# A change to a kernel

A Trainium2 kernel in raw Bass. Each change is traced through the code before it is run; then its result is given, and at the end why.

## The inputs

The reference program's inputs, by name, type and shape:

~~~text
x: float32 [64, 64, 1024]
itok_B_3_7: int32 [64]
itok_B_4_50: int32 [64]
L0_cond_A: float32 [8, 1024, 16]
L0_cond_B: float32 [8, 16, 1024]
L0_ffn_W_base: float32 [1024, 1024]
L0_ffn_b_base: float32 [1024]
L0_ffn_lora_A: float32 [16, 8, 1024]
L0_ffn_lora_B: float32 [16, 1024, 8]
L0_ffn_router_W: float32 [16, 1024]
L0_ffn_router_b: float32 [16]
L0_ffn_domain_prior: float32 [16]
L0_ffn_active: int32 [4]
L1_cond_A: float32 [64, 1024, 16]
L1_cond_B: float32 [64, 16, 1024]
L1_ffn_W: float32 [1024, 1024]
L1_ffn_b: float32 [1024]
L1_ffn_A: float32 [4, 8, 1024]
L1_ffn_Bm: float32 [4, 1024, 8]
L1_ffn_Wr: float32 [4, 1024]
~~~

## The kernel

This version passes the check below. Parts that the changes do not touch are left out, as marked.

~~~python
from contextlib import ExitStack
import concourse.bass as bass
from concourse import mybir
F32 = mybir.dt.float32
F32R = mybir.dt.float32r
BF16 = mybir.dt.bfloat16
I32 = mybir.dt.int32
ALU = mybir.AluOpType
ACT = mybir.ActivationFunctionType
AX = mybir.AxisListType
P = 128
D = 1024
KT = D // P
SEQS = 64
LEN = 64
RANK = 16
GROUP = 8
STEPS = SEQS // GROUP
TOK = GROUP * LEN
HALF = TOK // 2
HSEQ = GROUP // 2
HR_ = HSEQ * RANK
ADAPT0 = 8
EXP = 4
ER = 8
LR = EXP * ER
FC = EXP * (ER + 1)
HC = P + LR + 2
CH = 4
KC = KT // CH
TT = TOK // P
SLOT = KT * RANK
PACK = KT * (2 * ER + 1) + 2
SLOTS = 2 * CH
POOL_CHUNKS = (2, 6)
POOL_LOADS = 4
WIDE = D + FC
WIDE_PARTS = ((slice(0, 384), 0), (slice(768, WIDE), 1), (slice(384, 768), 2))
F_PART = 1
F_AT = D - 768
QUARTERS = (2, 3, 0, 1)
EPS = 1e-12
L1ROWS = (slice(0, HR_), slice(HR_, P))
L0ROWS = (slice(HR_, P), slice(0, HR_))
E0ROWS = (slice(HR_, HR_ + LR), slice(0, LR))
E1ROWS = (slice(HR_ + LR, P), slice(LR, 2 * LR))
def two_layer_adapter_lora(nc, x_in, id0_row, all_ids, a0, b0_tab, ab1_tab, w0, w1, exp0, exp0_rows,
                           exp1_in, exp1_rows, bias, identity, marks, out):
    with ExitStack() as ctx:
        def sb(name, shape, dt=F32):
            return ctx.enter_context(nc.sbuf_tensor(name, shape, dt))
        def split(name, shape):
            return sb(name + "_hi", shape, F32R), sb(name + "_lo", shape, F32R)
        def sem(name):
            return ctx.enter_context(nc.semaphore(name))
        def bank(name):
            return ctx.enter_context(nc.psum_tensor(name, [P, 512], F32))
        xraw = [sb(f"xraw{i}", [P, KT, TOK]) for i in range(2)]
        slots = [t[:, KC * i:KC * (i + 1), :].rearrange("p k t -> p (k t)") for t in xraw for i in range(CH)]
        xs = split("xs", [P, KT, HALF])
        abraw = sb("abraw", [P, GROUP, 2, SLOT])
        b0raw = sb("b0raw", [P, GROUP, SLOT])
        bst = split("bst", [P, KT, 4, HR_])
        a1s = split("a1s", [P, KT, GROUP * RANK])
        w1s_hi = sb("w1s_hi", [P, KT, WIDE], F32R)
        w1s_at = nc.sbuf_base
        w1s = (w1s_hi, sb("w1s_lo", [P, KT, WIDE], F32R))
        w1_plain = nc.alloc_sbuf_tensor_at("w1_plain", [P, KT, WIDE], F32, offset=w1s_at)
        m0s = split("m0s", [P, D])
# ... lines 70 to 89 left out
        ident = sb("ident", [P, P])
        mark = sb("mark", [P, HALF + P], BF16)
        mask = mark[:, 0:HALF].rearrange("p (a t) -> p a t", a=1).to_broadcast([P, 2, HALF])
        adapter_of = mark[:, HALF:]
        idi = sb("idi", [P, 2, STEPS], I32)
        idf = sb("idf", [P, 2, STEPS])
# ... lines 96 to 99 left out
        hr_hi, hr_lo = hr[:, :, 0, :], hr[:, :, 1, :]
        exp1_hi, exp1_lo = (w[:, :, D:WIDE] for w in w1s)
        zs = hsb[:].rearrange("p a n -> p (a n)")[:, 0:TT * FC].rearrange("p (j e c) -> p j e c", j=TT, e=EXP)
        a0raw = b0raw[:].rearrange("p b n -> p (b n)")
        w0raw = slots
        m0f = rows_raw = k1_plain[:]
        w1raw = [w1_plain[:, k, 0:D] for k in range(KT)]
        exp0_raw = lp[:, 0:EXP * PACK].rearrange("p (e n) -> p e n", e=EXP)
        exp0_zl = exp0_raw[:, :, 0:KT * (ER + 1)].rearrange("p e (k c) -> p e k c", k=KT)
# ... lines 109 to 111 left out
        exp1_raw = cm[:, 0:KT * FC].rearrange("p (k c) -> p k c", c=FC)
        a0s = a1s
        w0s = w1s
        ps_p, ps_s, ps_z, ps_h, ps_t = (bank(n) for n in ("ps_p", "ps_s", "ps_z", "ps_h", "ps_t"))
        ps_d = [bank(f"ps_d{i}") for i in range(3)]
        ids_in, ident_in, marks_in, exp0_in, exp1_sem, rows_in, a0_in = (
            sem(n) for n in ("ids_in", "ident_in", "marks_in", "exp0_in", "exp1_in", "rows_in", "a0_in"))
        w0_in = [sem(f"w0_in{i}") for i in range(KT)]
        w1_in = [sem(f"w1_in{i}") for i in range(KT)]
        x_in_sem = [sem(f"x_in{i}") for i in range(CH)]
        x0_in = [sem(f"x0_in{i}") for i in range(CH)]
        gathered = sem("gathered")
        stored = [sem(f"stored{i}") for i in range(CH)]
        init_done = sem("init_done")
        a0_hi, a0_lo, small_hi, small_lo, rows_hi, rows_lo = (
            sem(n) for n in ("a0_hi", "a0_lo", "small_hi", "small_lo", "rows_hi", "rows_lo"))
        w0_hi, w0_lo, w0_used, w1_hi, w1_lo, w1_lo_pool = (
            sem(n) for n in ("w0_hi", "w0_lo", "w0_used", "w1_hi", "w1_lo", "w1_lo_pool"))
        m0_done, m0_hi, m0_copy, m0_lo, m0t_done, m0t_hi, m0t_lo = (
            sem(n) for n in ("m0_done", "m0_hi", "m0_copy", "m0_lo", "m0t_done", "m0t_hi", "m0t_lo"))
        bias_step, ln_done = sem("bias_step"), sem("ln_done")
        x_hi, x_lo, x_lo_dve, x_used = (sem(n) for n in ("x_hi", "x_lo", "x_lo_dve", "x_used"))
        b_hi, b_lo, a_hi, a_lo = (sem(n) for n in ("b_hi", "b_lo", "a_hi", "a_lo"))
        cm_done, c0_hi, c0_lo, sel_built, sel_done = (
            sem(n) for n in ("cm_done", "c0_hi", "c0_lo", "sel_built", "sel_done"))
        k1_hi, k1_lo, h_done, h_sum, h_copied, ht_done, ht_hi, ht_lo = (
            sem(n) for n in ("k1_hi", "k1_lo", "h_done", "h_sum", "h_copied", "ht_done", "ht_hi", "ht_lo"))
        m1_done, m1_hi, m1_lo, f1_lo = (sem(n) for n in ("m1_done", "m1_hi", "m1_lo", "f1_lo"))
        z_done, sm_step, exp_done, alpha_done, l_done, t_done, l_hi, l_lo = (
            sem(n) for n in ("z_done", "sm_step", "exp_done", "alpha_done", "l_done", "t_done", "l_hi", "l_lo"))
        z_sum, q_done, qm_done, c1_done, c1_hi, c1_lo = (
            sem(n) for n in ("z_sum", "q_done", "qm_done", "c1_done", "c1_hi", "c1_lo"))
        d_done, d_out = sem("d_done"), sem("d_out")
        block = ctx.enter_context(nc.Block())
        def steps(eng, body, apart=1):
            body(0, 0, False)
            with eng.Fori(0, (STEPS - 1 - apart) // 2) as turn:
                for u in range(2):
                    body(2 * turn + (u + 1), (u + 1) % 2, False)
            for g in range(STEPS - apart, STEPS):
                body(g, g % 2, g == STEPS - 1)
        def b_quarter(tensor, q):
            return tensor[:, :, q, :].rearrange("p k (b r) -> p b k r", b=HSEQ)
        def b_raw(q):
            seqs = slice(0, HSEQ) if q >= 2 else slice(HSEQ, GROUP)
            raw = abraw[:, seqs, 0, :] if q in (1, 2) else b0raw[:, seqs, :]
            return raw.rearrange("p b (k r) -> p b k r", k=KT)
        a_raw = abraw[:, :, 1, :].rearrange("p b (k r) -> p b k r", k=KT)
        def result_banks(last):
            return ps_d + [ps_p, ps_h] if last else ps_d
        def after_split(eng, k):
            if k in POOL_CHUNKS:
                eng.wait_ge(w1_lo_pool, POOL_CHUNKS.index(k) + 1)
            else:
                eng.wait_ge(w1_lo, k + 1 - sum(c < k for c in POOL_CHUNKS))
        def after_step(eng, signal, count):
            if not (isinstance(count, int) and count == 0):
                eng.wait_ge(signal, count)
        @block.sync
        def _(sp):
            def load_x(g, par, i):
                sp.dma_start(xraw[par][:, KC * i:KC * (i + 1), :],
                             x_in[bass.ds(g, 1), :, KC * i:KC * (i + 1), :]
                             .rearrange("a p k t -> p (a k) t")).then_inc(x_in_sem[i], 16)
            def values(first, count, limit):
                return nc.values_load_multi_w_load_instructions(
                    ids[0:1, bass.ds(first, count)], (mybir.EngineType.SP,), min_val=0, max_val=limit - 1)[1]
            def pick(g):
                return tuple(zip(values(g * GROUP, GROUP, ADAPT0), values(g * GROUP + SEQS, GROUP, SEQS)))
            def gather(picks, seqs):
                for b in seqs:
                    n0, n1 = picks[b]
                    sp.dma_start(b0raw[:, b, :],
                                 b0_tab[bass.ds(n0, 1)].rearrange("a p n -> p (a n)")).then_inc(gathered, 16)
                    sp.dma_start(abraw[:, b, :, :].rearrange("p a n -> p (a n)"),
                                 ab1_tab[bass.ds(n1, 1)].rearrange("a p n -> p (a n)")).then_inc(gathered, 16)
            sp.dma_start(ids[:], all_ids).then_inc(ids_in, 16)
            sp.dma_start(a0raw, a0).then_inc(a0_in, 16)
            for k in range(4):
                sp.dma_start(w0raw[k], w0[k]).then_inc(w0_in[k], 16)
            sp.wait_ge(ids_in, 16)
            experts = values(2 * SEQS, EXP, 16)
            for e, n in enumerate(experts):
                sp.dma_start(exp0_raw[:, e, :], exp0[bass.ds(n, 1)].rearrange("a p n -> p (a n)")
                             ).then_inc(exp0_in, 16)
            picks = pick(0)
            sp.wait_ge(a0_lo, 1)
            gather(picks, range(GROUP))
            for k in range(POOL_LOADS, KT):
                if k < KT - 1:
                    sp.wait_ge(w0_used, k + 1)
                else:
                    sp.wait_ge(m0_done, 1)
                sp.dma_start(w1raw[k], w1[k]).then_inc(w1_in[k], 16)
            sp.wait_ge(m0t_done, 1)
            for e, n in enumerate(experts):
                r0 = E0ROWS[0].start + e * ER
                sp.dma_start(rows_raw[r0:r0 + ER, :],
                             exp0_rows[bass.ds(n, 1)].rearrange("a r o -> (a r) o")).then_inc(rows_in, 16)
            sp.dma_start(rows_raw[E1ROWS[0], :], exp1_rows).then_inc(rows_in, 16)
            for i in range(CH):
                sp.wait_ge(w0_lo, CH + i + 1)
                load_x(1, 1, i)
            picks = pick(1)
            sp.wait_ge(b_lo, 4)
            sp.wait_ge(a_lo, 1)
            gather(picks, range(GROUP))
            def body(g, par, last):
                ahead = not (isinstance(g, int) and g >= STEPS - 2)
                if ahead:
                    picks = pick(g + 2)
                    sp.wait_ge(a_lo, g + 2)
                    gather(picks, range(GROUP))
                for i in range(CH):
                    sp.wait_ge(d_out, KT * g + KC * (i + 1))
                    sp.dma_start(out[bass.ds(g, 1), :, KC * i:KC * (i + 1), :]
                                 .rearrange("a p k t -> p (a k) t"),
                                 xraw[par][:, KC * i:KC * (i + 1), :]).then_inc(stored[i], 16)
                    if ahead and i > 0:
                        sp.wait_ge(stored[i - 1], 16 * g + 16)
                        load_x(g + 2, par, i - 1)
                if ahead:
                    sp.wait_ge(stored[CH - 1], 16 * g + 16)
                    load_x(g + 2, par, CH - 1)
            steps(sp, body, 3)
            for i in range(CH):
                sp.wait_ge(stored[i], 16 * STEPS)
        @block.tensor
        def _(pe):
            def product(acc, left, right, first=True, final=True):
                (lh, ll), (rh, rl) = left, right
                pe.matmul(acc, lh, rh, start=first, stop=False, skip_group_check=True)
                pe.matmul(acc, lh, rl, start=False, stop=False, skip_group_check=True)
                return pe.matmul(acc, ll, rh, start=False, stop=final, skip_group_check=True)
            def stacked(acc, high, low, right, first=True, final=True):
                n = right.shape[-1]
                pe.matmul(acc, high, right.rearrange("p a n -> p (a n)"), start=first, stop=False,
                          skip_group_check=True)
                return pe.matmul(acc[:, 0:n], low, right[:, 0, :], start=False, stop=final,
                                 skip_group_check=True)
            def part(pair, *index):
                return tuple(t[index] for t in pair)
            ALL = slice(None)
            def wide_product(n, adapters, weights, k):
                cols, at = WIDE_PARTS[n]
                return product(ps_d[at][:, 0:cols.stop - cols.start], part(adapters, ALL, k, ALL),
                               part(weights, ALL, k, cols), k == 0, k == KT - 1)
            def project(g, half):
                pe.wait_ge(b_lo, 4 * g + 2 * half + 2)
                if half == 0:
                    after_step(pe, cm_done, g)
                for kc in range(CH):
                    if half == 0:
                        pe.wait_ge(x_lo, 6 * g + kc + 1)
                    elif kc % 2 == 0:
                        pe.wait_ge(x_lo, 6 * g + CH + kc // 2 + 1)
                    else:
                        pe.wait_ge(x_lo_dve, 2 * g + kc // 2 + 1)
                    for k in range(KC * kc, KC * (kc + 1)):
                        cols = tuple(t[:, k, 2 - 2 * half:4 - 2 * half, :].rearrange("p a n -> p (a n)")
                                     for t in bst)
                        mm = product(ps_p[:, half * HALF:(half + 1) * HALF], cols, part(xs, ALL, k, ALL),
                                     k == 0, k == KT - 1)
                    mm.then_inc(x_used, 1)
            def stay_busy(count):
                for _ in range(count):
                    pe.matmul(ps_z[:], k2[0][:, 0:P], k2[1][:], start=True, stop=True, skip_group_check=True)
            pe.wait_ge(init_done, 1)
            stay_busy(18)
            pe.wait_ge(a0_lo, 1)
            for k in range(KT):
                pe.wait_ge(w0_lo, k + 1)
                for n in (0, 2):
                    mm = wide_product(n, a0s, w0s, k)
                if k == 4:
                    pe.wait_ge(small_lo, 1)
                for f in range(2 * (k - 4), 2 * (k - 3)) if k >= 4 else ():
                    wide_product(F_PART, a0s, w0s, f).then_inc(*((w0_used, 1) if f < KT - 1 else (m0_done, 1)))
            stay_busy(3)
            pe.wait_ge(ident_in, 16)
            def turn_m0(k):
                to = ps_s if k < KT // 2 else ps_t
                return pe.transpose(to[:, (k % 4) * P:(k % 4 + 1) * P], m0f[:, k * P:(k + 1) * P], ident[:])
            for n in range(3):
                pe.wait_ge(m0_copy, n + 1)
                for k in ((0, 1, 2), (6, 7), (3, 4, 5))[n]:
                    mm = turn_m0(k)
            mm.then_inc(m0t_done, 1)
            stay_busy(6)
            project(0, 0)
            project(0, 1)
            pe.wait_ge(m0t_lo, 2)
            pe.wait_ge(small_lo, 4)
            pe.wait_ge(init_done, 1)
            def body(g, par, last):
                after_step(pe, h_sum, 2 * g)
                for k in range(KT):
                    high, low = (t[:, k, 1:3, :].rearrange("p a n -> p (a n)") for t in bst)
                    mm = stacked(ps_h[:, 0:2 * HC], high, low, hr[:, k, :, :],
                                 k == 0, k == KT - 1)
                mm.then_inc(h_done, 1)
                pe.wait_ge(sel_built, 2 * g + 2)
                pe.wait_ge(c0_lo, g + 1)
                after_step(pe, c1_done, 2 * g)
                for half in range(2):
                    cols = slice(half * HALF, (half + 1) * HALF)
                    pe.matmul(ps_s[:, cols], sel[:, half, :], c0s[0][:, cols], start=True, stop=False,
                              skip_group_check=True)
                    mm = pe.matmul(ps_s[:, cols], sel[:, half, :], c0s[1][:, cols], start=False, stop=True,
                                   skip_group_check=True)
                mm.then_inc(sel_done, 1)
                def wide(n, chunks=range(KT)):
                    for k in chunks:
                        if isinstance(g, int) and g == 0 and n == 0:
                            if k > 1:
                                stay_busy(2)
                            after_split(pe, k)
                        mm = wide_product(n, a1s, w1s, k)
                    if k == KT - 1:
                        mm.then_inc(m1_done, 1)
                def route(layer, coefs, weights):
                    for j in range(TT):
                        if layer == 1 and j % 2 == 0:
                            pe.wait_ge(c1_lo, 2 * g + j // 2 + 1)
                        high, low = part(coefs, ALL, slice(j * P, (j + 1) * P))
                        mm = stacked(ps_z[:, j * 2 * FC:(j + 1) * 2 * FC], high, low,
                                     weights[:, j // 2, :, :] if layer else weights[:])
                    mm.then_inc(z_done, 1)
                def turn():
                    for j in range(TT):
                        at = j * P + (j // 2) * HR_
                        mm = pe.transpose(ps_t[:, j * P:(j + 1) * P], lp[:, at:at + P], ident[:])
                    mm.then_inc(t_done, 1)
                pe.wait_ge(a_lo, g + 1)
                after_step(pe, d_out, KT * g)
                wide(0)
# ... lines 348 to 363 left out
                for half in range(2):
                    cols = slice(half * HALF, (half + 1) * HALF)
                    mm = product(ps_s[:, cols], part(hls, ALL, half, ALL), part(k2, ALL, cols), False, True)
                mm.then_inc(q_done, 1)
                banks = result_banks(last)
                def from_layer0(m):
                    product(banks[m % len(banks)][:], part(m0s, ALL, slice(m * P, (m + 1) * P)), part(k1, ALL, ALL),
                            True, False)
                def start_results(tiles):
                    for m in tiles:
                        if m < 3:
                            pe.wait_ge(m1_lo, 6 * g + (4, 4, 6)[m])
                        from_layer0(m)
# ... lines 377 to 402 left out
        def _(act):
            def copy(dst, src):
                return act.activation(dst, src, ACT.Copy)
            def split_x(g, par, half, chunks=range(CH)):
                n = 2 * g + half
                for i in chunks:
                    if isinstance(g, int) and g == 0:
                        act.wait_ge(x0_in[i], 16)
                    else:
                        act.wait_ge(x_in_sem[i], 16 * g)
                    if not (isinstance(n, int) and n == 0):
                        act.wait_ge(x_used, CH * n + (i + 1 - CH))
                    copy(xs[0][:, KC * i:KC * (i + 1), :],
                         xraw[par][:, KC * i:KC * (i + 1), half * HALF:(half + 1) * HALF]).then_inc(x_hi, 1)
            def split_b(g):
                act.wait_ge(gathered, 16 * 2 * GROUP * (g + 1))
                for q in QUARTERS:
                    copy(b_quarter(bst[0], q), b_raw(q)).then_inc(b_hi, 1)
            def split_a(g):
                act.wait_ge(gathered, 16 * 2 * GROUP * (g + 1))
                copy(a1s[0][:].rearrange("p k (b r) -> p b k r", b=GROUP), a_raw).then_inc(a_hi, 1)
            def h_and_k1(g):
                act.wait_ge(h_sum, 2 * g + 2)
                copy(hsb[:, 1, HR_:HR_ + LR], hsb[:, 1, 0:LR]).then_inc(h_copied, 1)
                act.wait_ge(sel_done, g + 1)
                copy(k1[0][:], ps_s[:]).then_inc(k1_hi, 1)
            def c0_high(g):
                act.wait_ge(cm_done, g + 1)
                copy(c0s[0][:], cm[:]).then_inc(c0_hi, 1)
            act.wait_ge(a0_in, 16)
            copy(a0s[0][:].rearrange("p k n -> p (k n)"), a0raw).then_inc(a0_hi, 1)
            for k in range(KT):
# ... lines 435 to 439 left out
                act.wait_ge(w0_in[k], 16)
                copy(w0s[0][:, k, 0:D], w0raw[k]).then_inc(w0_hi, 1)
            act.wait_ge(bias_step, 1)
            act.activation(cb[:, 1, :], cb[:, 0, :], ACT.Ln).then_inc(ln_done, 1)
            def m0_high(n):
                cols, at = WIDE_PARTS[n]
                width = min(cols.stop, D) - cols.start
                to = slice(cols.start, cols.start + width)
                if n == F_PART:
                    copy(f0s[:, 0, :], ps_d[at][:, F_AT:F_AT + FC])
                copy(m0s[0][:, to], ps_d[at][:, 0:width]).then_inc(m0_hi, 1)
            split_x(0, 0, 0, range(CH))
            act.wait_ge(m0_done, 1)
            for n in range(3):
                act.wait_ge(m0_copy, n + 1)
                m0_high(n)
            split_b(0)
            act.wait_ge(m0t_done, 1)
            for h, src in enumerate((ps_s, ps_t)):
                copy(hr_hi[:, 4 * h:4 * h + 4, 0:P], src[:].rearrange("p (k n) -> p k n", n=P)
                     ).then_inc(m0t_hi, 1)
            for k in range(KT):
                act.wait_ge(w1_in[k], 16)
                copy(w1s[0][:, k, 0:D], w1raw[k]).then_inc(w1_hi, 1)
                if k == 0:
                    split_x(0, 0, 1, [0, 1])
                if k == 1:
                    split_x(0, 0, 1, [2, 3])
                if k == 2:
                    split_a(0)
                    act.wait_ge(exp1_sem, 32)
                    copy(exp1_hi, exp1_raw).then_inc(small_hi, 1)
                    copy(hr_hi[:, :, P + LR:P + LR + 1], bia[:, 0, :].rearrange("p (k a) -> p k a", a=1)
                         ).then_inc(small_hi, 1)
                if k == 5:
                    c0_high(0)
            def experts_high():
                act.wait_ge(rows_in, 16 * (EXP + 1))
                for half in range(2):
                    copy(m1x[0][L0ROWS[half], half, :], rows_raw[L0ROWS[0], :]).then_inc(rows_hi, 1)
            act.wait_ge(ln_done, 1)
            act.activation(ex[:, 0, :], cb[:, 1, :], ACT.Exp)
            experts_high()
            act.wait_ge(rows_lo, 2)
            h_and_k1(0)
            def body(g, par, last):
                first = isinstance(g, int) and g == 0
                if not first:
                    h_and_k1(g)
                if not last and not first:
                    split_b(g + 1)
                def wide_high(n):
                    cols, at = WIDE_PARTS[n]
                    width = min(cols.stop, D) - cols.start
                    act.wait_ge(m1_done, 3 * g + n + 1)
                    for half in range(2):
                        if n == F_PART:
                            copy(f1s[L1ROWS[half], half, 0, :], ps_d[at][L1ROWS[half], F_AT:F_AT + FC])
                        copy(m1x[0][L1ROWS[half], half, cols.start:cols.start + width],
                             ps_d[at][L1ROWS[half], 0:width]).then_inc(m1_hi, 1)
                def coef_high(layer):
                    act.wait_ge(t_done, 2 * g + layer + 1)
                    for half in range(2):
                        rows, cols = (E0ROWS, E1ROWS)[layer][half], slice(half * HALF, (half + 1) * HALF)
                        copy(k2[0][rows, cols], ps_t[rows, cols]).then_inc(l_hi, 1)
                def softmax_exp(layer):
                    act.wait_ge(sm_step, 9 * g + 4 * layer + 3)
                    act.activation(ex[:], lg[:], ACT.Exp).then_inc(exp_done, 1)
                wide_high(0)
                act.wait_ge(ht_done, g + 1)
                copy(hts[0][:], ps_t[:, 0:P]).then_inc(ht_hi, 1)
                for half in range(2):
                    rows = E0ROWS[half]
                    copy(hls[0][rows, half, :], ps_t[rows, P:2 * P]).then_inc(ht_hi, 1)
                if not last and not first:
                    split_x(g + 1, 1 - par, 0, [0, 1])
                softmax_exp(0)
                wide_high(1)
                coef_high(0)
                if first:
                    split_x(g + 1, 1 - par, 0, [0])
                    split_b(g + 1)
                    split_x(g + 1, 1 - par, 0, [1])
                if not last:
                    split_x(g + 1, 1 - par, 0, [2, 3])
                wide_high(2)
                if not last:
                    split_x(g + 1, 1 - par, 1, [0])
                act.wait_ge(c1_done, 2 * g + 1)
                for half in range(2):
                    cols = slice(half * HALF, (half + 1) * HALF)
                    if half == 1:
                        act.wait_ge(c1_done, 2 * g + 2)
                    copy(k2[0][L1ROWS[half], cols], cm[L1ROWS[half], cols]).then_inc(c1_hi, 1)
                if not last:
                    split_x(g + 1, 1 - par, 1, range(1, CH))
                softmax_exp(1)
                if not last:
                    split_a(g + 1)
                coef_high(1)
                if not last:
                    c0_high(g + 1)
            steps(act, body)
        @block.vector
        def _(dve):
            def low(dst, whole, high):
                return dve.tensor_tensor(dst, whole, high.bitcast(F32), ALU.subtract)
            def masked(g):
                dve.wait_ge(x_used, 2 * CH * (g + 1))
                dve.tensor_tensor(cm[:].rearrange("p (a t) -> p a t", a=2),
                                  ps_p[:].rearrange("p (a t) -> p a t", a=2), mask, ALU.mult).then_inc(cm_done, 1)
            def select(g):
                after_step(dve, sel_done, g)
                for half in range(2):
                    dve.tensor_scalar(sel[:, half, :], adapter_of, idf[:, half, bass.ds(g, 1)], None,
                                      ALU.is_equal).then_inc(sel_built, 1)
            def h_to_sbuf(g):
                whole = hsb[:].rearrange("p a n -> p (a n)")
                dve.wait_ge(h_done, g + 1)
                for half in range(2):
                    dve.tensor_reduce(whole[L1ROWS[half], 0:HC],
                                      ps_h[L1ROWS[1 - half], 0:2 * HC].rearrange("p (a n) -> p n a", a=2),
                                      AX.X, ALU.add).then_inc(h_sum, 1)
            def k1_low(g):
                dve.wait_ge(k1_hi, g + 1)
                low(k1[1][:], ps_s[:], k1[0][:]).then_inc(k1_lo, 1)
            def c0_low(g):
                dve.wait_ge(c0_hi, g + 1)
                low(c0s[1][:], cm[:], c0s[0][:]).then_inc(c0_lo, 1)
            def split_b(g):
                for n, q in enumerate(QUARTERS):
                    dve.wait_ge(b_hi, 4 * g + n + 1)
                    low(b_quarter(bst[1], q), b_raw(q), b_quarter(bst[0], q)).then_inc(b_lo, 1)
            def split_x_odd(g, par, chunks):
                for i in chunks:
                    dve.wait_ge(x_hi, 2 * CH * g + CH + i + 1)
                    low(xs[1][:, KC * i:KC * (i + 1), :], xraw[par][:, KC * i:KC * (i + 1), HALF:],
                        xs[0][:, KC * i:KC * (i + 1), :]).then_inc(x_lo_dve, 1)
            for t in (*hls, f1s, *k2):
                dve.memset(t[:].bitcast(F32), 0.0)
            dve.memset(hr[:, :, :, HC - 1:HC].bitcast(F32), 0.0)
            dve.memset(hsb[:, 1, :], 0.0).then_inc(init_done, 1)
            dve.wait_ge(a0_hi, 1)
            low(a0s[1][:].rearrange("p k n -> p (k n)"), a0raw, a0s[0][:].rearrange("p k n -> p (k n)")
                ).then_inc(a0_lo, 1)
            for k in range(KT):
                if k == 4:
                    dve.wait_ge(small_hi, 2)
                    dve.tensor_scalar(cb[:, 0, :], exp0_prior, EPS, None, ALU.add).then_inc(bias_step, 1)
                    low(exp0s[1].rearrange("p k (e c) -> p e k c", e=EXP), exp0_zl,
                        exp0s[0].rearrange("p k (e c) -> p e k c", e=EXP)).then_inc(small_lo, 1)
                    low(hr_lo[:, :, P:P + LR].rearrange("p k (e r) -> p e k r", e=EXP), exp0_cols,
                        hr_hi[:, :, P:P + LR].rearrange("p k (e r) -> p e k r", e=EXP)).then_inc(small_lo, 1)
                dve.wait_ge(w0_hi, k + 1)
                low(w0s[1][:, k, 0:D], w0raw[k], w0s[0][:, k, 0:D]).then_inc(w0_lo, 1)
            dve.wait_ge(m0_done, 1)
            for n in range(3):
                cols, at = WIDE_PARTS[n]
                width = min(cols.stop, D) - cols.start
                dve.tensor_copy(m0f[:, cols.start:cols.start + width], ps_d[at][:, 0:width]).then_inc(m0_copy, 1)
            split_b(0)
            for i, n in enumerate(range(3)):
                cols, at = WIDE_PARTS[n]
                width = min(cols.stop, D) - cols.start
                to = slice(cols.start, cols.start + width)
                dve.wait_ge(m0_hi, i + 1)
                if n == F_PART:
                    low(f0s[:, 1, :], ps_d[at][:, F_AT:F_AT + FC], f0s[:, 0, :])
                low(m0s[1][:, to], ps_d[at][:, 0:width], m0s[0][:, to]).then_inc(m0_lo, 1)
            for h, src in enumerate((ps_s, ps_t)):
                dve.wait_ge(m0t_hi, h + 1)
                low(hr_lo[:, 4 * h:4 * h + 4, 0:P], src[:].rearrange("p (k n) -> p k n", n=P),
                    hr_hi[:, 4 * h:4 * h + 4, 0:P]).then_inc(m0t_lo, 1)
            dve.wait_ge(marks_in, 32)
            dve.tensor_copy(idf[:], idi[:]).then_inc(bias_step, 1)
            for k in range(KT):
                if k not in POOL_CHUNKS:
                    dve.wait_ge(w1_hi, k + 1)
                    low(w1s[1][:, k, 0:D], w1raw[k], w1s[0][:, k, 0:D]).then_inc(w1_lo, 1)
                if k in (0, 1):
                    split_x_odd(0, 0, [2 * k + 1])
                if k == 2:
                    dve.wait_ge(small_hi, 4)
                    low(exp1_lo, exp1_raw, exp1_hi).then_inc(small_lo, 1)
                    low(hr_lo[:, :, P + LR:P + LR + 1], bia[:, 0, :].rearrange("p (k a) -> p k a", a=1),
                        hr_hi[:, :, P + LR:P + LR + 1]).then_inc(small_lo, 1)
                if k == 4:
                    dve.wait_ge(bias_step, 2)
                    dve.wait_ge(small_lo, 3)
                    masked(0)
                    select(0)
                if k == 5:
                    h_to_sbuf(0)
                    c0_low(0)
            def routing_constants():
                dve.tensor_tensor(bsum[:], bia[:, 0, :], bia[:, 1, :], ALU.add).then_inc(bias_step, 1)
                dve.wait_ge(ln_done, 1)
                dve.tensor_tensor(cb[:, 0, :], cb[:, 1, :], exp0_routerb, ALU.add).then_inc(bias_step, 1)
                dve.wait_ge(bias_step, 4)
                dve.memset(lp[:], 0.0).then_inc(init_done, 1)
                dve.wait_ge(init_done, 2)
            def experts_low():
                dve.wait_ge(rows_hi, 2)
                for half in range(2):
                    low(m1x[1][L0ROWS[half], half, :], rows_raw[L0ROWS[0], :], m1x[0][L0ROWS[0], 0, :]
                        ).then_inc(rows_lo, 1)
            experts_low()
            k1_low(0)
            def body(g, par, last):
                first = isinstance(g, int) and g == 0
                if not first:
                    h_to_sbuf(g)
                    k1_low(g)
                if not last and not first:
                    split_b(g + 1)
                def wide_low(n):
                    cols, at = WIDE_PARTS[n]
                    width = min(cols.stop, D) - cols.start
                    to = slice(cols.start, cols.start + width)
                    for half in range(2):
                        dve.wait_ge(m1_hi, 6 * g + 2 * n + half + 1)
                        low(m1x[1][L1ROWS[half], half, to], ps_d[at][L1ROWS[half], 0:width],
                            m1x[0][L1ROWS[half], half, to]).then_inc(m1_lo, 1)
                        if n == F_PART:
                            low(f1s[L1ROWS[half], half, 1, :], ps_d[at][L1ROWS[half], F_AT:F_AT + FC],
                                f1s[L1ROWS[half], half, 0, :]).then_inc(f1_lo, 1)
                def coef_low(layer):
                    for half in range(2):
                        rows, cols = (E0ROWS, E1ROWS)[layer][half], slice(half * HALF, (half + 1) * HALF)
                        dve.wait_ge(l_hi, 4 * g + 2 * layer + half + 1)
                        low(k2[1][rows, cols], ps_t[rows, cols], k2[0][rows, cols]).then_inc(l_lo, 1)
                def softmax(layer):
                    at = 9 * g + (4 if layer else 0)
                    dve.wait_ge(z_done, 2 * g + layer + 1)
                    dve.tensor_reduce(zs, ps_z[:, 0:TT * 2 * FC].rearrange("p (j a e c) -> p j e c a", j=TT,
# ... lines 675 to 720 left out
                for half in range(2):
                    cols = slice(half * HALF, (half + 1) * HALF)
                    dve.scalar_tensor_tensor(out=ps_s[:, cols], in0=ps_s[:, cols], scalar=hb,
                                             in1=mark[:, 0:HALF], op0=ALU.add, op1=ALU.mult
                                             ).then_inc(qm_done, 1)
                    dve.wait_ge(qm_done, 2 * g + half + 1)
                    dve.tensor_tensor(cm[:, cols], cm[:, cols], ps_s[:, cols], ALU.add).then_inc(c1_done, 1)
                for half in range(2):
                    cols = slice(half * HALF, (half + 1) * HALF)
                    dve.wait_ge(c1_hi, 2 * g + half + 1)
                    low(k2[1][L1ROWS[half], cols], cm[L1ROWS[half], cols], k2[0][L1ROWS[half], cols]
                        ).then_inc(c1_lo, 1)
                if not last:
                    split_x_odd(g + 1, 1 - par, [1])
                if last:
                    wide_low(2)
                softmax(1)
                if not last:
                    wide_low(2)
                coef_low(1)
                if not last:
                    masked(g + 1)
                banks = result_banks(last)
                for m in range(KT):
                    dve.wait_ge(d_done, KT * g + m + 1)
                    dve.scalar_tensor_tensor(out=xraw[par][:, m, :], in0=banks[m % len(banks)][:],
                                             scalar=bsum[:, m:m + 1], in1=xraw[par][:, m, :],
                                             op0=ALU.add, op1=ALU.add).then_inc(d_out, 1)
                    if not last and m == 1:
                        select(g + 1)
                    if not last and m == 2:
                        c0_low(g + 1)
            steps(dve, body)
        @block.gpsimd
        def _(pool):
            def low(dst, whole, high):
                return pool.tensor_tensor(dst, whole, high.bitcast(F32), ALU.subtract)
            def split_x(g, par, half, chunks):
                for i in chunks:
                    pool.wait_ge(x_hi, 2 * CH * g + CH * half + i + 1)
                    low(xs[1][:, KC * i:KC * (i + 1), :],
                        xraw[par][:, KC * i:KC * (i + 1), half * HALF:(half + 1) * HALF],
                        xs[0][:, KC * i:KC * (i + 1), :]).then_inc(x_lo, 1)
            def split_a(g):
                pool.wait_ge(a_hi, g + 1)
                low(a1s[1][:].rearrange("p k (b r) -> p b k r", b=GROUP), a_raw,
                    a1s[0][:].rearrange("p k (b r) -> p b k r", b=GROUP)).then_inc(a_lo, 1)
            def split_w1(k):
                pool.wait_ge(w1_hi, k + 1)
                low(w1s[1][:, k, 0:D], w1raw[k], w1s[0][:, k, 0:D]).then_inc(w1_lo_pool, 1)
            pool.dma_start(ident[:], identity).then_inc(ident_in, 16)
            pool.wait_ge(w0_in[0], 16)
            for k in range(CH, KT):
                pool.dma_start(w0raw[k], w0[k]).then_inc(w0_in[k], 16)
            pool.dma_start(mark[:], marks).then_inc(marks_in, 16)
            pool.dma_start(idi[:], id0_row).then_inc(marks_in, 16)
            for i in range(CH):
                pool.wait_ge(w0_lo, i + 2)
                pool.dma_start(xraw[0][:, KC * i:KC * (i + 1), :], x_in[0, :, KC * i:KC * (i + 1), :]
                               ).then_inc(x0_in[i], 16)
            pool.dma_start(exp1_raw.rearrange("p k c -> p (k c)"), exp1_in).then_inc(exp1_sem, 16)
            pool.dma_start(bia[:], bias).then_inc(exp1_sem, 16)
            for k in range(POOL_LOADS):
                pool.wait_ge(w0_used, k + 1)
                pool.dma_start(w1raw[k], w1[k]).then_inc(w1_in[k], 16)
            split_x(0, 0, 0, range(CH))
            split_x(0, 0, 1, (0, 2))
            split_w1(POOL_CHUNKS[0])
            split_a(0)
            split_w1(POOL_CHUNKS[1])
            def body(g, par, last):
                if not last:
                    split_x(g + 1, 1 - par, 0, range(CH))
                    split_x(g + 1, 1 - par, 1, (0, 2))
                    split_a(g + 1)
            steps(pool, body)
def kernel(x, itok_B_3_7, itok_B_4_50, L0_cond_A, L0_cond_B, L0_ffn_W_base, L0_ffn_b_base, L0_ffn_lora_A,
           L0_ffn_lora_B, L0_ffn_router_W, L0_ffn_router_b, L0_ffn_domain_prior, L0_ffn_active, L1_cond_A,
           L1_cond_B, L1_ffn_W, L1_ffn_b, L1_ffn_A, L1_ffn_Bm, L1_ffn_Wr):
    import numpy as np
    import concourse.bacc as bacc
    from concourse.bass_utils import run_bass_kernel_spmd
# ... lines 803 to 807 left out
    def tiles(a):
        return np.swapaxes(a.reshape(*a.shape[:-1], KT, P), -1, -2)
    n_exp = EA.shape[0]
    rows = np.arange(P)
    seq_of_row, seq_of_col = rows % HR_ // RANK, np.arange(HALF) // LEN
    marks = np.concatenate([
        seq_of_row[:, None] == seq_of_col[None, :],
# ... lines 815 to 818 left out
    named = {
# ... lines 820 to 827 left out
        "w0": W0.T.reshape(KT, P, D),
        "w1": W1.T.reshape(KT, P, D),
        "exp0": np.concatenate([
            tiles(np.concatenate([EA, RW[:, None, :]], axis=1)).transpose(0, 2, 3, 1).reshape(n_exp, P, -1),
# ... lines 832 to 842 left out
    for name, a in named.items():
        a = np.ascontiguousarray(a)
        arrays[name] = a
        args.append(nc.dram_tensor(name, a.shape, mybir.dt.from_np(a.dtype), kind="ExternalInput").ap())
    out = nc.dram_tensor("out", (STEPS, P, KT, TOK), F32, kind="ExternalOutput").ap()
# ... lines 848 to 852 left out
~~~

## The check

Each version is built for the chip and then run in the instruction-level simulator with its race detector on. The run must end, and the outputs must be finite and agree with the reference within bounds. A version can fail by a data race, a semaphore race, a deadlock, NaN or inf, wrong values, a read of memory that it has not written, or a refusal by the build. The simulator fills memory that was never written with NaN and refuses most reads of bytes that still belong to an earlier tile.

## Change 1, to the kernel above

~~~diff
--- before.py
+++ after.py
@@ -32,8 +32,6 @@
 SLOT = KT * RANK
 PACK = KT * (2 * ER + 1) + 2
 SLOTS = 2 * CH
-POOL_CHUNKS = (2, 6)
-POOL_LOADS = 4
 WIDE = D + FC
 WIDE_PARTS = ((slice(0, 384), 0), (slice(768, WIDE), 1), (slice(384, 768), 2))
 F_PART = 1
@@ -125,10 +123,11 @@
         init_done = sem("init_done")
         a0_hi, a0_lo, small_hi, small_lo, rows_hi, rows_lo = (
             sem(n) for n in ("a0_hi", "a0_lo", "small_hi", "small_lo", "rows_hi", "rows_lo"))
-        w0_hi, w0_lo, w0_used, w1_hi, w1_lo, w1_lo_pool = (
-            sem(n) for n in ("w0_hi", "w0_lo", "w0_used", "w1_hi", "w1_lo", "w1_lo_pool"))
+        w0_hi, w0_lo, w0_used, w1_hi, w1_lo = (
+            sem(n) for n in ("w0_hi", "w0_lo", "w0_used", "w1_hi", "w1_lo"))
         m0_done, m0_hi, m0_copy, m0_lo, m0t_done, m0t_hi, m0t_lo = (
             sem(n) for n in ("m0_done", "m0_hi", "m0_copy", "m0_lo", "m0t_done", "m0t_hi", "m0t_lo"))
+        x_first_lo = sem("x_first_lo")
         bias_step, ln_done = sem("bias_step"), sem("ln_done")
         x_hi, x_lo, x_lo_dve, x_used = (sem(n) for n in ("x_hi", "x_lo", "x_lo_dve", "x_used"))
         b_hi, b_lo, a_hi, a_lo = (sem(n) for n in ("b_hi", "b_lo", "a_hi", "a_lo"))
@@ -159,11 +158,6 @@
         a_raw = abraw[:, :, 1, :].rearrange("p b (k r) -> p b k r", k=KT)
         def result_banks(last):
             return ps_d + [ps_p, ps_h] if last else ps_d
-        def after_split(eng, k):
-            if k in POOL_CHUNKS:
-                eng.wait_ge(w1_lo_pool, POOL_CHUNKS.index(k) + 1)
-            else:
-                eng.wait_ge(w1_lo, k + 1 - sum(c < k for c in POOL_CHUNKS))
         def after_step(eng, signal, count):
             if not (isinstance(count, int) and count == 0):
                 eng.wait_ge(signal, count)
@@ -197,7 +191,7 @@
             picks = pick(0)
             sp.wait_ge(a0_lo, 1)
             gather(picks, range(GROUP))
-            for k in range(POOL_LOADS, KT):
+            for k in range(KT):
                 if k < KT - 1:
                     sp.wait_ge(w0_used, k + 1)
                 else:
@@ -261,12 +255,14 @@
                 if half == 0:
                     after_step(pe, cm_done, g)
                 for kc in range(CH):
-                    if half == 0:
-                        pe.wait_ge(x_lo, 6 * g + kc + 1)
+                    if isinstance(g, int) and g == 0:
+                        pe.wait_ge((x_lo, x_first_lo)[half], kc + 1)
+                    elif half == 0:
+                        pe.wait_ge(x_lo, 6 * g - 2 + kc + 1)
                     elif kc % 2 == 0:
-                        pe.wait_ge(x_lo, 6 * g + CH + kc // 2 + 1)
+                        pe.wait_ge(x_lo, 6 * g - 2 + CH + kc // 2 + 1)
                     else:
-                        pe.wait_ge(x_lo_dve, 2 * g + kc // 2 + 1)
+                        pe.wait_ge(x_lo_dve, 2 * g - 2 + kc // 2 + 1)
                     for k in range(KC * kc, KC * (kc + 1)):
                         cols = tuple(t[:, k, 2 - 2 * half:4 - 2 * half, :].rearrange("p a n -> p (a n)")
                                      for t in bst)
@@ -297,7 +293,7 @@
                 for k in ((0, 1, 2), (6, 7), (3, 4, 5))[n]:
                     mm = turn_m0(k)
             mm.then_inc(m0t_done, 1)
-            stay_busy(6)
+            stay_busy(14)
             project(0, 0)
             project(0, 1)
             pe.wait_ge(m0t_lo, 2)
@@ -324,8 +320,8 @@
                     for k in chunks:
                         if isinstance(g, int) and g == 0 and n == 0:
                             if k > 1:
-                                stay_busy(2)
-                            after_split(pe, k)
+                                stay_busy(3)
+                            pe.wait_ge(w1_lo, k + 1)
                         mm = wide_product(n, a1s, w1s, k)
                     if k == KT - 1:
                         mm.then_inc(m1_done, 1)
@@ -453,25 +449,25 @@
             for n in range(3):
                 act.wait_ge(m0_copy, n + 1)
                 m0_high(n)
-            split_b(0)
             act.wait_ge(m0t_done, 1)
             for h, src in enumerate((ps_s, ps_t)):
                 copy(hr_hi[:, 4 * h:4 * h + 4, 0:P], src[:].rearrange("p (k n) -> p k n", n=P)
                      ).then_inc(m0t_hi, 1)
+            split_b(0)
+            split_x(0, 0, 1, [0, 1])
             for k in range(KT):
                 act.wait_ge(w1_in[k], 16)
                 copy(w1s[0][:, k, 0:D], w1raw[k]).then_inc(w1_hi, 1)
                 if k == 0:
-                    split_x(0, 0, 1, [0, 1])
+                    split_x(0, 0, 1, [2, 3])
                 if k == 1:
-                    split_x(0, 0, 1, [2, 3])
-                if k == 2:
-                    split_a(0)
                     act.wait_ge(exp1_sem, 32)
                     copy(exp1_hi, exp1_raw).then_inc(small_hi, 1)
                     copy(hr_hi[:, :, P + LR:P + LR + 1], bia[:, 0, :].rearrange("p (k a) -> p k a", a=1)
                          ).then_inc(small_hi, 1)
-                if k == 5:
+                if k == 2:
+                    split_a(0)
+                if k == 4:
                     c0_high(0)
             def experts_high():
                 act.wait_ge(rows_in, 16 * (EXP + 1))
@@ -570,6 +566,11 @@
                 for n, q in enumerate(QUARTERS):
                     dve.wait_ge(b_hi, 4 * g + n + 1)
                     low(b_quarter(bst[1], q), b_raw(q), b_quarter(bst[0], q)).then_inc(b_lo, 1)
+            def split_first_x(chunks):
+                for i in chunks:
+                    dve.wait_ge(x_hi, CH + i + 1)
+                    low(xs[1][:, KC * i:KC * (i + 1), :], xraw[0][:, KC * i:KC * (i + 1), HALF:],
+                        xs[0][:, KC * i:KC * (i + 1), :]).then_inc(x_first_lo, 1)
             def split_x_odd(g, par, chunks):
                 for i in chunks:
                     dve.wait_ge(x_hi, 2 * CH * g + CH + i + 1)
@@ -597,7 +598,6 @@
                 cols, at = WIDE_PARTS[n]
                 width = min(cols.stop, D) - cols.start
                 dve.tensor_copy(m0f[:, cols.start:cols.start + width], ps_d[at][:, 0:width]).then_inc(m0_copy, 1)
-            split_b(0)
             for i, n in enumerate(range(3)):
                 cols, at = WIDE_PARTS[n]
                 width = min(cols.stop, D) - cols.start
@@ -612,23 +612,28 @@
                     hr_hi[:, 4 * h:4 * h + 4, 0:P]).then_inc(m0t_lo, 1)
             dve.wait_ge(marks_in, 32)
             dve.tensor_copy(idf[:], idi[:]).then_inc(bias_step, 1)
+            split_b(0)
+            split_first_x((0, 1))
             for k in range(KT):
-                if k not in POOL_CHUNKS:
-                    dve.wait_ge(w1_hi, k + 1)
-                    low(w1s[1][:, k, 0:D], w1raw[k], w1s[0][:, k, 0:D]).then_inc(w1_lo, 1)
-                if k in (0, 1):
-                    split_x_odd(0, 0, [2 * k + 1])
-                if k == 2:
+                dve.wait_ge(w1_hi, k + 1)
+                low(w1s[1][:, k, 0:D], w1raw[k], w1s[0][:, k, 0:D]).then_inc(w1_lo, 1)
+                if k == 0:
+                    split_first_x((2, 3))
+                if k == 1:
                     dve.wait_ge(small_hi, 4)
                     low(exp1_lo, exp1_raw, exp1_hi).then_inc(small_lo, 1)
                     low(hr_lo[:, :, P + LR:P + LR + 1], bia[:, 0, :].rearrange("p (k a) -> p k a", a=1),
                         hr_hi[:, :, P + LR:P + LR + 1]).then_inc(small_lo, 1)
-                if k == 4:
+                if k == 2:
+                    dve.wait_ge(a_hi, 1)
+                    low(a1s[1][:].rearrange("p k (b r) -> p b k r", b=GROUP), a_raw,
+                        a1s[0][:].rearrange("p k (b r) -> p b k r", b=GROUP)).then_inc(a_lo, 1)
+                if k == 3:
                     dve.wait_ge(bias_step, 2)
                     dve.wait_ge(small_lo, 3)
                     masked(0)
                     select(0)
-                if k == 5:
+                if k == 4:
                     h_to_sbuf(0)
                     c0_low(0)
             def routing_constants():
@@ -765,9 +770,6 @@
                 pool.wait_ge(a_hi, g + 1)
                 low(a1s[1][:].rearrange("p k (b r) -> p b k r", b=GROUP), a_raw,
                     a1s[0][:].rearrange("p k (b r) -> p b k r", b=GROUP)).then_inc(a_lo, 1)
-            def split_w1(k):
-                pool.wait_ge(w1_hi, k + 1)
-                low(w1s[1][:, k, 0:D], w1raw[k], w1s[0][:, k, 0:D]).then_inc(w1_lo_pool, 1)
             pool.dma_start(ident[:], identity).then_inc(ident_in, 16)
             pool.wait_ge(w0_in[0], 16)
             for k in range(CH, KT):
@@ -780,14 +782,7 @@
                                ).then_inc(x0_in[i], 16)
             pool.dma_start(exp1_raw.rearrange("p k c -> p (k c)"), exp1_in).then_inc(exp1_sem, 16)
             pool.dma_start(bia[:], bias).then_inc(exp1_sem, 16)
-            for k in range(POOL_LOADS):
-                pool.wait_ge(w0_used, k + 1)
-                pool.dma_start(w1raw[k], w1[k]).then_inc(w1_in[k], 16)
             split_x(0, 0, 0, range(CH))
-            split_x(0, 0, 1, (0, 2))
-            split_w1(POOL_CHUNKS[0])
-            split_a(0)
-            split_w1(POOL_CHUNKS[1])
             def body(g, par, last):
                 if not last:
                     split_x(g + 1, 1 - par, 0, range(CH))
~~~

### Trace

1. Hunks in order.
- Constants `POOL_CHUNKS` and `POOL_LOADS` go.
- Semaphores: `w1_lo_pool` goes and `x_first_lo` comes, so the printed count is unchanged.
- `after_split` goes.
- SP loads all eight `w1raw[k]`.
- PE `project`: step 0 waits on `x_lo` or `x_first_lo`; later steps use `6 * g - 2` and `2 * g - 2`.
- PE: `stay_busy` counts become 14 and 3; `wide(0)` waits `w1_lo, k + 1`.
- ACT: `split_b(0)` moves behind the `hr_hi` copies; second-half `split_x`, the exp1 copies and `c0_high(0)` move.
- DVE: `split_first_x` is new; `split_b(0)` moves; all w1 lows and the first `a1s` low run here; `masked`, `select`, `h_to_sbuf` and `c0_low` come one chunk earlier.
- Pool: w1 loads, w1 lows, step 0's second-half x and first `split_a` go.

2. SP loads. `w1s_at = nc.sbuf_base` is read after `w1s_hi` is allocated and before `w1s_lo`, so `w1_plain` lies on `w1s_lo`. Loading chunk k therefore overwrites `w0s` low chunk k. Can PE still be reading it? At k=4 PE issues parts 0 and 2 of chunk 4, then F_PART f=0,1; at k=7, f=6,7. Always f ≤ k, so f is each chunk's last read. `w0_used` reaches f+1 for f≤6, and f=7 gives `m0_done`. SP waits `w0_used` 1 for k=0, 4 for k=3, 7 for k=6, and `m0_done` for k=7. Matmuls complete in program order, as the Trainium skill's TensorE page states, so each load follows the last reader. Each `w1_in[k]` gets one 16.

3. SP order. Before this loop SP needs `ids_in` and `a0_lo` 1. PE's first `w0_used` needs `w0_lo` 5 and `small_lo` 1; w0 chunks 4 to 7 come from Pool and exp0 was issued earlier by SP. Nothing there needs a w1 load. The later `m0t_done` wait also lies before any use of w1.

4. The w1 split. ACT waits `w1_in[k]`, copies to `w1s[0]`, and increments `w1_hi`. The load followed PE's last read of that w0 chunk, so the high overwrite is ordered too. DVE waits `w1_hi, k + 1` and subtracts in place on `w1s[1]`. Chunks 2 and 6 now take that route, with source and destination the same bytes element for element. DVE alone increments `w1_lo`: 1 at k=0, 3 at k=2, 8 at k=7. PE's `k + 1` matches all of them.

5. `x_lo` counts. Pool gives 4 at step 0 and 6 at every later step. Before step g≥1 the total is 4 + 6(g-1) = 6g-2. For g=1, half 0 waits 5 to 8; half 1 waits 9 and 10 for chunks 0 and 2. For g=4: 23 to 26, then 27 and 28. For g=7: 41 to 44, then 45 and 46. All agree. `x_lo_dve` gains 2 per step from g=1: waits 1,2 at g=1, 7,8 at g=4 and 13,14 at g=7. The missing [3] call of `split_x_odd` falls in left-out DVE lines, which the diff does not touch. The literal test `isinstance(g, int) and g == 0` is false for register steps, as it should be.

6. Step 0's second x half. ACT chunk i waits `x_used` CH + (i+1-CH) = i+1, so PE has read xs chunk i of half 0. `x_hi` becomes 5..8. DVE `split_first_x` waits `CH + i + 1` = 5..8, writes `xs[1]`, and gives `x_first_lo` 1..4; PE waits exactly 1..4. The earlier Pool write of that chunk precedes PE's read, so the write pair is ordered as well. Later Pool writes for g=1 wait `x_hi` 9 to 12, whose ACT copies wait `x_used` 5 to 8: PE has consumed DVE's halves first.

7. Does moving `split_b(0)` close a cycle? ACT: `m0t_done`, `hr_hi` copies, `split_b`, then x chunks 0,1, which need `x_used` 1,2. PE's `project(0, 0)` needs `b_lo` 2 and `x_lo` 1..4. `x_lo` comes from Pool after `x_hi` 1..4, issued by ACT before `m0_done`. `b_lo` comes from DVE after the m0 lows, `m0t_hi` 2 and `marks_in` 32. `m0t_hi` is ACT's, ahead of `split_b`; marks are an early Pool load. DVE runs `split_b` before it waits `x_hi` 5. No cycle here.

8. The w1 loop.
- k=0: ACT copies, then x chunks 2,3 on `x_used` 3,4. DVE waits `w1_hi` 1, then `x_hi` 7,8. PE can finish `project(0, 1)`, giving `x_used` 8.
- k=1: ACT waits `exp1_sem` 32 and raises `small_hi` to 4. DVE waits 4 and raises `small_lo` to 3, then 4.
- k=2: ACT `split_a`, DVE `a_lo` 1.
- k=3: DVE `masked(0)` needs `x_used` 8, already reachable, then `select(0)` gives `sel_built` 2.
- k=4: ACT `c0_high` needs `cm_done` 1 from DVE k=3. DVE needs `w1_hi` 5, which ACT gives before `c0_high`. `h_to_sbuf` needs `h_done` 1, whose PE work needs `m0t_lo` 2 and `small_lo` 4. `c0_low` then needs `c0_hi` 1.
PE's next waits are `sel_built` 2, `c0_lo` 1, `a_lo` 1 and `w1_lo` 1..8. All are reachable, and DVE k=5..7 needs nothing of PE.

9. Does `masked(0)` overwrite `exp1_raw`, which lies in `cm`, too early? ACT's read ended before `small_hi` reached 4, awaited at DVE k=1. DVE's own read is covered by `dve.wait_ge(small_lo, 3)`. `idf` is covered by `bias_step` 2. `exp1_hi` and `exp1_lo` overwrite columns D:WIDE only after both engines waited `m0_done`.

10. `a_lo` now has two incrementing engines. Can Pool's increment meet the wait for 1? Pool's `split_a(1)` waits `a_hi` 2; ACT raises that after `gathered` 512; SP issues those gathers after `sp.wait_ge(a_lo, 1)`. So DVE's increment strictly precedes Pool's. `a1s` shares bytes with `a0s`; ACT and DVE both waited `m0_done`, so PE's reads are done. Pool's later low write follows ACT's `m1_done` 3 wait in step 0.

11. PSUM. With `split_b(0)` gone from between, DVE reads `ps_d` bank n after `m0_hi` n+1 while ACT reads another bank; ACT touches a bank only after `m0_copy`. For `ps_s` and `ps_t`, `m0t_hi` separates ACT from DVE per bank. PE's selection into `ps_s` follows `m0t_lo` 2. The extra `stay_busy` matmuls write only `ps_z` and read `k2` zeroed before `init_done`; step 0's routes and `k2` writes come behind `wide(0)`.

12. Operands. The DVE `a1s` low uses the same views as Pool's, in SBUF, legal for DVE; the x low has the form of `split_x_odd`. No SBUF is added. Left-out lines could name `after_split` or `w1_lo_pool`; no printed line does.

13. The riskiest new access is DVE's `split_first_x` on `xs[1]` with its shifted counts; `dve.wait_ge(x_hi, CH + i + 1)` and PE's `x_first_lo` wait close it, and the 6g-2 base agrees. The shared `a_lo` is ordered by SP's wait. No fault is found, so a pass is expected.

Verdict before the run: it passes the check (chance of passing: 90 in 100).

### Result

The version passed the check. It also gave the right result on a Trainium2 chip.

## Why change 1 passed

A near version failed with a semaphore race:

~~~text
SemaphoreRace: DVE (I-3625) increments semaphore 158:x_lo from 4 to 5 and is not ordered after PE (I-1885)'s wait for it >= 2, which can be met by Pool (I-4289) (incremented it to 2) and also by this update: on hardware the wait may pass after either.
~~~

From that version to this one:

~~~diff
--- before.py
+++ after.py
@@ -128,4 +128,5 @@
         m0_done, m0_hi, m0_copy, m0_lo, m0t_done, m0t_hi, m0t_lo = (
             sem(n) for n in ("m0_done", "m0_hi", "m0_copy", "m0_lo", "m0t_done", "m0t_hi", "m0t_lo"))
+        x_first_lo = sem("x_first_lo")
         bias_step, ln_done = sem("bias_step"), sem("ln_done")
         x_hi, x_lo, x_lo_dve, x_used = (sem(n) for n in ("x_hi", "x_lo", "x_lo_dve", "x_used"))
@@ -255,10 +256,12 @@
                     after_step(pe, cm_done, g)
                 for kc in range(CH):
-                    if half == 0:
-                        pe.wait_ge(x_lo, 6 * g + kc + 1)
+                    if isinstance(g, int) and g == 0:
+                        pe.wait_ge((x_lo, x_first_lo)[half], kc + 1)
+                    elif half == 0:
+                        pe.wait_ge(x_lo, 6 * g - 2 + kc + 1)
                     elif kc % 2 == 0:
-                        pe.wait_ge(x_lo, 6 * g + CH + kc // 2 + 1)
+                        pe.wait_ge(x_lo, 6 * g - 2 + CH + kc // 2 + 1)
                     else:
-                        pe.wait_ge(x_lo_dve, 2 * g + kc // 2 + 1)
+                        pe.wait_ge(x_lo_dve, 2 * g - 2 + kc // 2 + 1)
                     for k in range(KC * kc, KC * (kc + 1)):
                         cols = tuple(t[:, k, 2 - 2 * half:4 - 2 * half, :].rearrange("p a n -> p (a n)")
@@ -564,8 +567,9 @@
                     dve.wait_ge(b_hi, 4 * g + n + 1)
                     low(b_quarter(bst[1], q), b_raw(q), b_quarter(bst[0], q)).then_inc(b_lo, 1)
-            def split_x_even(i):
-                dve.wait_ge(x_hi, CH + i + 1)
-                low(xs[1][:, KC * i:KC * (i + 1), :], xraw[0][:, KC * i:KC * (i + 1), HALF:],
-                    xs[0][:, KC * i:KC * (i + 1), :]).then_inc(x_lo, 1)
+            def split_first_x(chunks):
+                for i in chunks:
+                    dve.wait_ge(x_hi, CH + i + 1)
+                    low(xs[1][:, KC * i:KC * (i + 1), :], xraw[0][:, KC * i:KC * (i + 1), HALF:],
+                        xs[0][:, KC * i:KC * (i + 1), :]).then_inc(x_first_lo, 1)
             def split_x_odd(g, par, chunks):
                 for i in chunks:
@@ -610,12 +614,10 @@
             dve.tensor_copy(idf[:], idi[:]).then_inc(bias_step, 1)
             split_b(0)
-            split_x_even(0)
-            split_x_odd(0, 0, [1])
+            split_first_x((0, 1))
             for k in range(KT):
                 dve.wait_ge(w1_hi, k + 1)
                 low(w1s[1][:, k, 0:D], w1raw[k], w1s[0][:, k, 0:D]).then_inc(w1_lo, 1)
                 if k == 0:
-                    split_x_even(2)
-                    split_x_odd(0, 0, [3])
+                    split_first_x((2, 3))
                 if k == 1:
                     dve.wait_ge(small_hi, 4)
~~~

The easiest place to break is the second-half x split of step 0, whose chunks 0 and 2 move from Pool to DVE; DVE already had chunks 1 and 3. DVE's `dve.wait_ge(x_hi, CH + i + 1)` is 5 for chunk 0. ACT reaches it once `x_used` is 1, when PE has done only chunk 0 of `project(0, 0)`. PE's wait for Pool's chunk 1, value 2, may still be open, and nothing orders DVE's increment behind it or behind Pool's increment to 2.

In the near version `split_x_even` incremented `x_lo`, as Pool does. The message names that pair: DVE (I-3625) raises `x_lo` from 4 to 5, unordered after PE (I-1885)'s wait for >= 2, which Pool (I-4289) also can meet. The line is likely `split_x_even(0)`. If DVE's increment came second, PE could read `xs[1]` chunk 1 before Pool wrote it; that order was not run.

Here DVE increments `x_first_lo`, and PE waits on `(x_lo, x_first_lo)[half]`. Every printed `x_lo` increment is Pool's: 4 at step 0, then 6 per step, so the base `6 * g - 2` fits. In the kernel before the change Pool made all `x_lo` increments in queue order. The message points to the rule: a wait must not be open to an increment that can meet it in place of one it counts and that is ordered neither after it nor after the increments it counts.

The trace in hindsight. The forecast was right. Steps 5 and 6 decided it: the bases `6 * g - 2` and `2 * g - 2` recount correctly at g = 1, 4 and 7, and `x_first_lo` runs 1 to 4. What the trace left unsaid is why a second semaphore is used: step 6 matched counts and overwrites but did not ask whether DVE's increment could meet an open `x_lo` wait. Step 10 asked that for `a_lo`, where SP's `sp.wait_ge(a_lo, 1)` orders the two. Step 11's place for the routes, step 5's missing [3] call and step 12's absent names touch left-out lines. The pass settles the doubt about leftover names.

To carry over. When part of a job moves to another engine, check whether its increments can meet a wait still open for the first engine on the same semaphore, ordered neither after that wait nor after the increments it counts; matching totals do not show it. If the job gets its own semaphore, recount the later waits on both old ones.
